# A change to a kernel

A Trainium2 kernel in raw Bass. Each change is traced through the code before it is run; then its result is given, and at the end why.

## The inputs

From the reference program:

~~~python
kernel_name = 'mk_seq_postln_d1_jaxref_r8_310f0e'
~~~

The reference program's inputs, by name, type and shape:

~~~text
L0_attn_x: float32 [16, 512, 128]
L0_attn_Wq: float32 [128, 128]
L0_attn_Wk: float32 [128, 128]
L0_attn_Wv: float32 [128, 128]
L0_attn_Wo: float32 [128, 128]
L0_attn_G1: float32 [128, 8]
L0_attn_G2: float32 [8, 128]
L0_attn_gamma: float32 [128]
L0_attn_beta: float32 [128]
L0_attn_theta: float32 [16, 1, 8]
L0_ffn_router_w: float32 [8, 128]
L0_ffn_rg: float32 [8, 128, 512]
L0_ffn_ru: float32 [8, 128, 512]
L0_ffn_rd: float32 [8, 512, 128]
L0_ffn_sg: float32 [128, 1024]
L0_ffn_su: float32 [128, 1024]
L0_ffn_sd: float32 [1024, 128]
~~~

## The kernel

This version passes the check below. Parts that the changes do not touch are left out, as marked.

~~~python
import concourse.bass as bass
from concourse import mybir
from contextlib import ExitStack
f32 = mybir.dt.float32
f32r = mybir.dt.float32r
bf16 = mybir.dt.bfloat16
i32 = mybir.dt.int32
u32 = mybir.dt.uint32
ALU = mybir.AluOpType
ACT = mybir.ActivationFunctionType
AX = mybir.AxisListType
P = 128
D = 128
B, S = 16, 512
NC = S // P
T = 64
NS = S // T - 1
H, HD = 16, 8
E, FR, FS = 8, 512, 1024
CAP = int(1.25 * B * S / E)
SLOTS = E * CAP
RW = D + 3
NT = B * S
# ... lines 24 to 27 left out
DIRECT = 10
EARLY = B - LATE
GROUPS = [(0, 4), (4, 4), (8, 2)]
EPS = 1e-5
EPS_RMS = 2.0 ** -23
FAR = 16384.0
TWO_PI = [6.28125, 0.0019350051879882812, 3.01991598e-07]
MAGIC = 12582912.0
PI_IN = 3.1415925
def build(nc, x, wqk, wvg, g1t, g2, wo, gamma, beta, theta, rwt, rg, ru, rd, sg, su, sd, out):
    x_v = x.rearrange("b (c p) d -> b p c d", p=P)
    out_v = out.rearrange("b (c p) d -> b p c d", p=P)
    ctx = ExitStack()
    with ctx:
        def sb(name, shape, dt=f32):
            return ctx.enter_context(nc.sbuf_tensor(name, shape, dt))
        def sem(name):
            return ctx.enter_context(nc.semaphore(name))
# ... lines 46 to 51 stand in the diff
        before = sb("before", [P, P], bf16)
        ones = sb("ones", [P, P], bf16)
        headmask = sb("headmask", [P, 2, 64])
        bits = sb("bits", [P, 8])
        cosine = sb("cosine", [P, 1])
        iota8 = sb("iota8", [P, 2 * NC, 8])
        eoff = sb("eoff", [P, NC, 8])
        minus_half = sb("minus_half", [P, 8])
        gam = sb("gam", [P, D])
        bet = sb("bet", [P, D])
        empty = sb("empty", [P, CT * RW])
        zeros = sb("zeros", [P, D])
        theta_s = sb("theta_s", [P, 2])
        phase = sb("phase", [P, 2])
        table = sb("table", [P, 2, S])
        rwt_s = sb("rwt_s", [P, E])
        wo_s = sb("wo_s", [P, D])
        xgT_hi = sb("xgT_hi", [P, 2, CAP], f32r)
        xgT_lo = sb("xgT_lo", [P, 2, CAP], f32r)
# ... lines 71 to 76 stand in the diff
        xb = sb("xb", [P, 2, NC, D])
# ... lines 78 to 83 stand in the diff
        Kt = sb("Kt", [P, 2, NC, 256])
        VP = sb("VP", [P, 2, NC, 512])
        EM = sb("EM", [P, 2, 2, 8, T])
        SM = sb("SM", [P, NS, 128])
        oT = sb("oT", [P, 2, S])
        th = sb("th", [P, 2, S])
        y2 = sb("y2", [P, NC, D])
        pos_n = y2[:].rearrange("p c d -> p (c d)")
        wv = sb("wv", [P, NC, D])
        s1 = sb("s1", [P, NC, D])
        before_f, g1t_s, g2_s = wv[:, 0], s1[0:8, 0], s1[0:8, 1]
        x1 = sb("x1", [P, 2, NC, RW])
        x1T = sb("x1T", [P, S])
        st = sb("st", [P, NC, 6])
        mv = sb("mv", [P, NC, 2])
        mv2 = sb("mv2", [P, NC, 2])
# ... lines 100 to 121 left out
        sf = sb("sf", [P, 2, S])
        xs = empty[:, 0:2 * S].rearrange("p (i c d) -> p i c d", i=2, c=NC)
# ... lines 124 to 129 left out
        wd = flat(KT)[:, 0:2 * FR].rearrange("p (e f d) -> p e f d", e=2, f=FR // P)
        he = sb("he", [P, 2, FR // P, S])
        sraw = [flat(he)[:, 0:FS], flat(he)[:, FS:2 * FS]]
        hs = flat(he).rearrange("p (f n) -> p f n", n=S)
        ac = flat(QM)[:, 0:NB * NC * P].rearrange("p (i c d) -> p i c d", i=NB, c=NC)
        x1t = sb("x1t", [P, 2, NC, D])
        expert = sb("expert", [P, 1])
        second = sb("second", [P, CT])
        share = sb("share", [P, 2, CT])
        goal_i = sb("goal_i", [P, 2, CT], i32)
        mv3 = sb("mv3", [P, NB, NC, 2])
        minus_mean = sb("minus_mean", [P, NB, NC])
        rs3 = sb("rs3", [P, NB, NC])
        shift = sb("shift", [P, NB, NC])
        EB2 = ctx.enter_context(nc.psum_tensor("energy_banks", [P, 2, 512], f32))
        banks = [ctx.enter_context(nc.psum_tensor(f"bank{i}", [P, 512], f32)) for i in range(6)]
# ... lines 146 to 152 stand in the diff
        pe_kt = sem("k_by_token")
        pe_E = sem("energies")
        pe_S = sem("state_summed")
        pe_av0 = sem("first_block_out")
        pe_av = sem("attention_out")
        pe_wo = sem("wo_projected")
        pe_x1T = sem("x1_transposed")
        pe_lg = sem("logits")
        pe_gt = sem("shared_gate")
        pe_up = sem("shared_up")
        pe_dn = sem("shared_down")
        a_x1h = sem("x1hi_ready"); v_x1l = sem("x1lo_ready"); a_sf = sem("shared_silu"); v_h = sem("shared_hidden"); v_xs = sem("shared_added")
        pe_pos = sem("positions")
        a_xhi = sem("xhi_ready"); a_silu = sem("silu_ready"); a_v = sem("v_ready"); a_th = sem("gate_ready")
        a_kt = sem("kt_ready"); a_out = sem("out_copied"); a_x1T = sem("x1T_ready"); a_tw = sem("route_tanh")
        v_xlo = sem("xlo_ready"); v_qk = sem("qk_turned"); v_mask = sem("energies_masked"); v_S = sem("state_masked")
        v_y = sem("gated"); v_bn = sem("stats"); v_ag = sem("moments"); v_ve = sem("variance_eps"); v_ln = sem("ln_steps")
        v_x1 = sem("x1_ready"); v_lg = sem("logits_copied"); v_rt = sem("route_steps"); v_M = sem("choices_ready")
        v_gap = sem("gap_ready"); v_slot = sem("slots_ready"); v_pos = sem("positions_read")
        v_e0 = sem("first_expert_noted"); v_tok = sem("tokens_noted")
        v_M2 = sem("mean_square_steps"); v_P = sem("slot_steps")
# ... lines 174 to 179 stand in the diff
        e_w = sem("e_weights_split"); s_ld = sem("shared_loaded"); s_w = sem("shared_split")
        e_ix = sem("e_goal_steps"); e_goal = sem("e_goals")
        e_sc = (sem("e_scattered_even"), sem("e_scattered_odd"))
        m_ld = [sem(f"m_loaded{i}") for i in range(NB)]; m_st = [sem(f"m_stored{i}") for i in range(NB)]
        m_x1 = (sem("x1_loaded_even"), sem("x1_loaded_odd")); m_x1T = sem("m_x1_transposed"); m_a = sem("m_x1T_ready")
        pe_again = sem("rows_turned_again")
        m_s = sem("m_shift"); sp_x1b = sem("x1_stored")
        m_bn = sem("m_stats"); m_ag = sem("m_moments"); m_ve = sem("m_variance_eps"); m_r = sem("m_rstd"); m_o = sem("m_normed")
        def need(eng, s, value):
            if value > 0:
                eng.wait_ge(s, value)
        def last(n):
            return min(n, B - 1)
        def within(b, lo, hi):
            return lo <= b <= hi
        def stage1(eng, step, blocks=range(-1, B)):
            for b in blocks:
                step(b, b % 2)
        def shared_turn(b):
# ... lines 199 to 204 stand in the diff
            return DIRECT + 2 <= b < B
        def position_bank(b):
            if no_ffn(b):
                return GB[:, 0:8 * NC]
            return SBK[:, P:P + 8 * NC]
        def stage2(eng, step):
            for e in range(E):
                step(e, e % 2)
        def stage3(eng, group):
            for g in range(LATE + 1):
                group(g)
        def late(i):
            return (B - 4, B - 3, B - 1)[i]
        SPARE, RELOADED, AGAIN = DIRECT, DIRECT + 1, DIRECT + 2
        def rows_stored(b):
            return sum(16 if k < DIRECT + 4 else 32 for k in range(DIRECT + 2, b + 1) if k != B)
# ... lines 221 to 229 left out
        def _(sp):
            sp.dma_start(xin[:, 0], x_v[0]).then_inc(ld_x, 16)
            sp.dma_start(sq[:, 0], wqk).then_inc(ld_q, 16)
            sp.dma_start(theta_s[:], theta).then_inc(ld_t, 16)
            for dst, src in [(g1t_s, g1t), (g2_s, g2), (sq[:, 1, 0:D], wvg)]:
                sp.dma_start(dst, src).then_inc(ld_g, 16)
            for dst, src in [(bet[:], beta.rearrange("(o d) -> o d", o=1).broadcast_to([P, D])), (wo_s[:], wo), (rwt_s[:], rwt),
                             (gam[:], gamma.rearrange("(o d) -> o d", o=1).broadcast_to([P, D]))]:
                sp.dma_start(dst, src).then_inc(ld_w, 16)
            sp.wait_ge(ld_x, 16)
            sp.dma_start(xin[:, 1], x_v[1]).then_inc(ld_x, 16)
            sp.dma_start(sraw[0], sg).then_inc(s_ld, 16)
            sp.dma_start(sraw[1], su).then_inc(s_ld, 16)
            sp.dma_start(sd_s[:], sd.rearrange("(f p) d -> p f d", p=P)).then_inc(s_ld, 16)
            sp.wait_ge(c_pool, 1)
            sp.sem_inc(xs_free, 2)
            def load_weights(e, par):
                sp.dma_start(wraw[:, par, 0], rg[e]).then_inc(e_ld, 16)
                sp.dma_start(wraw[:, par, 1], ru[e]).then_inc(e_ld, 16)
                sp.dma_start(wd[:, par], rd[e].rearrange("(f p) d -> p f d", p=P)).then_inc(e_ld, 16)
# ... lines 250 to 256 stand in the diff
                    need(sp, g_xb, b + 1)
                    sp.dma_start(xin[:, par], x_v[b + 2]).then_inc(ld_x, 16)
                if no_ffn(b) or b == B + 1:
                    need(sp, v_x1, 4 * (b - 1))
                    sp.dma_start(sum_b[b - 2].rearrange("p (c d) -> p c d", c=NC), x1[:, par, :, 0:D]).then_inc(sp_x1b, 16)
                    if b < DIRECT + 4:
                        sp.wait_ge(sp_x1b, rows_stored(b))
                        sp.dma_start(x1t[:, par].rearrange("p c d -> p (c d)"), sum_b[b - 2]).then_inc(m_x1[par], 16)
                    else:
                        n = [late(i) for i in range(LATE)].index(b - 2)
                        sp.dma_start(x1_d[n].rearrange("p (c d) -> p c d", c=NC), x1[:, par, :, 0:D]).then_inc(sp_x1b, 16)
                        sp.wait_ge(sp_x1b, rows_stored(b))
                def keep_sum(q, m):
                    need(sp, v_xs, q + 1)
                    sp.dma_start(sum_b[m], xs[:, q % 2].rearrange("p c d -> p (c d)")).then_inc(sp_x1, 16)
                    need(sp, sp_x1, 16 * (q + 1))
# ... lines 273 to 278 stand in the diff
                    need(sp, v_qk, 4 * b + 6)
                    for g2 in (0, 1):
                        need(sp, pe_E, 8 * b + 4 * g2 + 4)
                        for h in range(8):
                            rows = slice(16 * h, 16 * h + 16)
                            sp.dma_start(QM[rows, g2, :, :, h % 4].rearrange("p t c n -> p (t c) n"),
                                         QT[rows, 1 - par, g2].rearrange("p t (c n) -> p (t c) n", c=2)).then_inc(g_qm[g2], 16)
                if b == B:
                    sp.wait_ge(pe_av, 4 * B)
                    load_weights(0, 0)
                    keep_sum(SPARE, DIRECT)
                if b == B + 1:
                    keep_sum(RELOADED, DIRECT + 1)
                    sp.wait_ge(g_sc, P * (B + 1))
                    load_rows(0, 0)
                    sp.wait_ge(e_ldx, 16)
# ... lines 295 to 337 left out
        def _(gp):
# ... lines 339 to 344 left out
            g.iota(pos_n, [[1, S]], base=0, channel_multiplier=0,
# ... lines 346 to 363 left out
            for n, rows in ((13, slice(0, T)), (14, slice(T, P))):
                gp.wait_ge(c_pool, n)
                g.affine_select(out=causal[rows], in_=causal[rows], compare_op=ALU.is_ge, fill=0.0, base=0,
# ... lines 367 to 376 left out
            g.iota(x1[:, 0, :, D], [[1, NC]], base=-2 * S, channel_multiplier=NC,
                   allow_small_or_imprecise_dtypes=True).then_inc(c_pool, 1)
            g.iota(x1[:, 1, :, D], [[1, NC]], base=-S, channel_multiplier=NC,
                   allow_small_or_imprecise_dtypes=True).then_inc(c_pool, 1)
            g.memset(expert[:], 0.0).then_inc(c_pool, 1)
            gp.wait_ge(c_sin, 1)
# ... lines 383 to 425 left out
            def split(k, kp):
                for i in (0, 1):
                    need(gp, e_ld, 48 * (k + 1))
                    g.tensor_copy(we_hi[:, kp, i], wraw[:, kp, i]).then_inc(e_w, 1)
                    need(gp, e_w, 4 * k + 2 * i + 1)
                    g.tensor_tensor(we_lo[:, kp, i], wraw[:, kp, i], we_hi[:, kp, i].bitcast(f32),
# ... lines 432 to 446 left out
            stage2(gp, step)
            def group(g):
                for n in range(FIRST_JOB[g], FIRST_JOB[g] + len(JOBS[g])):
                    i = n % NB
                    need(gp, m_ve, 2 * (n + 1))
                    need(gp, m_o, 4 * (n - NB + 1))
                    nc.gpsimd.tensor_tensor(rs3[:, i], ve[:], minus_half[:, 0:NC], ALU.pow).then_inc(m_r, 1)
                    need(gp, m_r, n + 1)
                    nc.gpsimd.tensor_tensor(shift[:, i], minus_mean[:, i], rs3[:, i], ALU.mult).then_inc(m_s, 1)
            stage3(gp, group)
        @block.scalar
        def _(act):
            a = nc.scalar
            act.wait_ge(c_pool, 1)
            a.activation(warm[:], zeros[:, 0:1], ACT.Silu).then_inc(c_warm, 1)
            def clear(t, count):
# ... lines 463 to 470 stand in the diff
            def copy_out(b, c, par):
                need(act, pe_av, 4 * b + c + 1)
                need(act, pe_wo, b - 1)
                a.activation(oT[:, par, P * c:P * (c + 1)], OB[:, P * c:P * (c + 1)], ACT.Copy).then_inc(a_out, 1)
            def values(f, par, i):
                need(act, pe_vg, 2 * f + i + 1)
                need(act, pe_av, 4 * (f - 1))
                for c in (0, 1):
                    src = PB[i][:, 256 * c:256 * c + D].rearrange("p (j i d) -> p j i d", j=4, i=4)
                    a.activation(vp_view(par, 2 * i + c), src, ACT.Copy).then_inc(a_v, 1)
                need(act, v_y, f - 1)
                src = PB[i][:].rearrange("p (c n) -> p c n", c=2)[:, :, D:2 * D]
                dst = th[:, par].rearrange("p (c n) -> p c n", c=NC)[:, 2 * i:2 * i + 2]
                a.activation(dst, src, ACT.Tanh, scale=0.5).then_inc(a_th, 1)
            def shared_silu(b, f, q=None):
                q = shared_turn(b) if q is None else q
# ... lines 487 to 490 left out
            def step(b, par):
                f, fp = b + 1, 1 - par
                front, core = within(b, -1, 14), within(b, 0, B - 1)
                if front:
                    need(act, pe_xT, f + 1)
                    need(act, pe_vg, 2 * f)
                    a.activation(xhi[:, 0], PB[0][:], ACT.Copy).then_inc(a_xhi, 1)
                if b == -1:
                    clear(flat(QM)[:, 0:32 * P], 32 * P).then_inc(z_qm, 1)
                if within(b, 2, B - 1):
                    need(act, pe_x1T, b - 1)
                    a.activation(x1T[:], PB[1][:], ACT.Copy).then_inc(a_x1T, 1)
                if 2 <= b <= DIRECT + 2:
                    need(act, a_x1T, b - 1)
                    a.activation(xhi[:, 1], x1T[:], ACT.Copy).then_inc(a_x1h, 1)
                if within(b, 1, B - 1):
                    copy_out(b - 1, 3, 1 - par)
                if front:
                    silu(f, fp, 0)
                shared_silu(b, 0)
                if core:
                    copy_out(b, 0, par)
                shared_silu(b, 1)
                if front:
                    silu(f, fp, 1)
                if b == -1:
                    act.wait_ge(c_dve, 18)
                    a.activation(table[:], table[:], ACT.Sin).then_inc(c_sin, 1)
                    act.wait_ge(z_vp, 1)
                if b == 0:
                    act.wait_ge(c_pool, 22)
                shared_silu(b, 2)
# ... lines 523 to 529 stand in the diff
                if front:
                    values(f, fp, 0)
                    values(f, fp, 1)
                shared_silu(b, 5)
                if front:
                    for i in (0, 1):
                        need(act, pe_kt, 2 * f + i + 1)
                        need(act, pe_S, NS * (f - 1))
                        a.activation(Kt[:, fp, 2 * i:2 * i + 2], PB[i][:].rearrange("p (c n) -> p c n", c=2),
                                     ACT.Copy).then_inc(a_kt, 1)
                if core:
                    copy_out(b, 2, par)
                shared_silu(b, 6)
                if no_ffn(b):
                    shared_silu(b, spare_turn(b, 0), SPARE)
                    shared_silu(b, spare_turn(b, 1), SPARE)
                if within(b, 2, B - 1):
# ... lines 547 to 562 left out
            a.activation(x1T[:], PB[1][:], ACT.Copy).then_inc(a_x1T, 1)
            act.wait_ge(pe_again, 1)
            act.wait_ge(pe_up, 8 * RELOADED)
            a.activation(xhi[:, 1], OB[:], ACT.Copy).then_inc(a_x1h, 1)
# ... lines 567 to 570 left out
            a.activation(x1T[:], PB[1][:], ACT.Copy).then_inc(a_x1T, 1)
# ... lines 572 to 576 left out
            a.activation(xhi[:, 1], OB[:], ACT.Copy).then_inc(a_x1h, 1)
            for f in range(8):
                spread_silu(AGAIN, f)
            def split_late(r, n):
                need(act, m_x1T, n)
                a.activation(x1T[:], PB[1][:], ACT.Copy).then_inc(m_a, 1)
                need(act, m_a, n)
                need(act, pe_up, 8 * r)
                a.activation(xhi[:, 1], x1T[:], ACT.Copy).then_inc(a_x1h, 1)
            def step(e, par):
                def split(k, kp, groups):
                    for i in groups:
# ... lines 589 to 592 left out
                        a.activation(xgT_hi[:, kp, P * t0:P * (t0 + n)], PB[(3 * kp + i) % 2][:, 0:P * n],
                                     ACT.Copy).then_inc(e_hi, 1)
                def group(n):
                    for f in range(4):
# ... lines 597 to 600 left out
                        a.activation(sq[:, f % 2, 0:w], EB[f % 2][:, 0:w], ACT.Silu).then_inc(e_silu, 1)
# ... lines 602 to 645 left out
        def _(dve):
# ... lines 647 to 650 left out
            def link(ins):
                n_c[0] += 1
                ins.then_inc(c_dve, 1)
                dve.wait_ge(c_dve, n_c[0])
# ... lines 655 to 659 left out
            link(v.tensor_copy(wqk_hi, sq[:, 0]))
            link(v.tensor_tensor(wqk_lo, sq[:, 0], wqk_hi.bitcast(f32), ALU.subtract))
            dve.wait_ge(a_xhi, 1)
            v.tensor_tensor(xlo[:, 0], PB[0][:], xhi[:, 0].bitcast(f32), ALU.subtract).then_inc(v_xlo, 1)
            dve.wait_ge(ld_g, 3 * 16)
            dve.wait_ge(c_g, 1)
            link(v.tensor_copy(sq[:, 1, D:2 * D], PB[1][:, 0:D]))
            link(v.tensor_copy(wvg_hi, sq[:, 1, 0:2 * D]))
            link(v.tensor_tensor(wvg_lo, sq[:, 1, 0:2 * D], wvg_hi.bitcast(f32), ALU.subtract))
            dve.wait_ge(ld_t, 16)
            link(v.tensor_scalar(table[:, 0], pos_n, theta_s[:, 0:1], None, ALU.mult))
            link(v.tensor_scalar(table[:, 1], pos_n, theta_s[:, 1:2], None, ALU.mult))
            link(v.tensor_scalar(turns, table[:], 0.15915494309189535, phase[:, 0:1], ALU.mult, ALU.add))
            link(v.tensor_scalar(turns, turns, MAGIC, None, ALU.add))
            link(v.tensor_scalar(turns, turns, MAGIC, None, ALU.subtract))
            for part in TWO_PI:
                link(v.scalar_tensor_tensor(table[:], turns, -part, table[:], ALU.mult, ALU.add))
            link(v.tensor_scalar(table[:], table[:], phase[:, 1:2], PI_IN, ALU.add, ALU.min))
            link(v.tensor_scalar(table[:], table[:], -PI_IN, None, ALU.max))
            dve.wait_ge(c_pool, 21)
# ... lines 680 to 692 stand in the diff
            def mask(b, par, c, i):
                if within(b, 0, B - 1):
                    need(dve, pe_E, 8 * b + 2 * c + i + 1)
                    need(dve, pe_av, 4 * b + c - 1)
                    v.tensor_tensor(EM[:, c % 2, i], EB2[:, i].rearrange("p (h n) -> p h n", h=8),
                                    causal[:].unsqueeze(1).broadcast_to([P, 8, T]), ALU.mult).then_inc(v_mask, 1)
                    k = 2 * c + i
                    if k < NS:
                        need(dve, pe_S, NS * b + k + 1)
                        need(dve, pe_av, 4 * (b - 1) + (k + 1) // 2 + 1)
                        v.tensor_tensor(SM[:, k], SBK[:, 0:128], headmask[:].rearrange("p t n -> p (t n)"),
                                        ALU.mult).then_inc(v_S, 1)
            def shared_add(q, rows):
                need(dve, pe_dn, q + 1)
                need(dve, xs_free, q + 1)
                v.tensor_tensor(xs[:, q % 2], rows, UB[:].rearrange("p (c d) -> p c d", c=NC), ALU.add).then_inc(v_xs, 1)
            def shared_hidden(b, f, q=None):
                q = shared_turn(b) if q is None else q
                if q is not None:
                    n = 8 * q + f
                    need(dve, a_sf, n + 1)
                    need(dve, pe_up, n + 1)
                    if f == 0:
                        need(dve, pe_dn, q)
                    v.tensor_tensor(hs[:, f], sf[:, f % 2], UB[:], ALU.mult).then_inc(v_h, 1)
# ... lines 718 to 724 left out
            def scale_x1(b, buf):
# ... lines 726 to 731 left out
                v.tensor_scalar(x1[:, buf, :, D], x1[:, buf, :, D], 2.0 * S, None, ALU.add).then_inc(v_tok, 1)
            def gate_norm(b):
                need(dve, pe_wo, b)
                need(dve, a_th, 2 * b)
                v.scalar_tensor_tensor(y2[:].rearrange("p c d -> p (c d)"), th[:, (b - 1) % 2], 1.0, PB[0][:], ALU.add,
                                       ALU.mult).then_inc(v_y, 1)
                need(dve, v_y, b)
# ... lines 739 to 762 left out
            def copy_logits(b):
                need(dve, pe_lg, b - 1)
                v.tensor_copy(lg[:].rearrange("p c e -> p (c e)"), PB[1][:, 0:8 * NC]).then_inc(v_lg, 1)
            def two_best(b):
                R = 9 * (b - 2)
                need(dve, v_lg, b - 1)
# ... lines 769 to 804 left out
            def step(b, par):
                f, fp = b + 1, 1 - par
                front = within(b, -1, 14)
                back, route = within(b, 1, B), within(b, 2, B + 1)
                mask(b, par, 0, 0)
                if within(b, 0, 14):
                    need(dve, a_xhi, f + 1)
                    need(dve, pe_vg, 2 * f)
                    v.tensor_tensor(xlo[:, 0], PB[0][:], xhi[:, 0].bitcast(f32), ALU.subtract).then_inc(v_xlo, 1)
                mask(b, par, 0, 1)
                if no_ffn(b - 1):
                    scale_x1(b - 1, par)
                if 2 <= b <= DIRECT + 2:
                    need(dve, a_x1h, b - 1)
                    v.tensor_tensor(xlo[:, 1], x1T[:], xhi[:, 1].bitcast(f32), ALU.subtract).then_inc(v_x1l, 1)
                if shared_turn(b - 1) is not None:
                    shared_add(b - 3, x1[:, 1 - par, :, 0:D])
                mask(b, par, 1, 0)
# ... lines 823 to 829 stand in the diff
                mask(b, par, 2, 0)
                shared_hidden(b, 2)
                if route:
# ... lines 833 to 843 stand in the diff
                if back:
                    centre(b)
                    add_input(b)
                mask(b, par, 3, 0)
                if b == B - 1:
                    mask(b, par, 3, 1)
                shared_hidden(b, 5)
                if back:
                    second_moments(b)
                    if no_ffn(b) and b < B - 1:
                        mask(b, par, 3, 1)
                    mean_square(b)
# ... lines 856 to 861 stand in the diff
                    mask(b, par, 3, 1)
                shared_hidden(b, 6)
                if route:
                    slots(b, par)
                if back and not no_ffn(b):
                    scale_x1(b, 1 - par)
                shared_hidden(b, 7)
            stage1(dve, step)
            def spread_hidden(r, f):
                n = 8 * r + f
                need(dve, a_sf, n + 1)
                need(dve, pe_up, n + 1)
                if f == 0:
                    need(dve, pe_dn, r)
                v.tensor_tensor(hs[:, f], sf[:, f % 2], (UB[:], EB2[:, 1])[f % 2], ALU.mult).then_inc(v_h, 1)
            def rows_lo(r):
                need(dve, a_x1h, r + 1)
                v.tensor_tensor(xlo[:, 1], OB[:], xhi[:, 1].bitcast(f32), ALU.subtract).then_inc(v_x1l, 1)
# ... lines 880 to 911 left out
            def step(e, par):
# ... lines 913 to 925 left out
                def split(k, kp, groups):
                    for i in groups:
# ... lines 928 to 931 left out
                        cols = slice(P * t0, P * (t0 + n))
                        v.tensor_tensor(xgT_lo[:, kp, cols], PB[(3 * kp + i) % 2][:, 0:P * n],
                                        xgT_hi[:, kp, cols].bitcast(f32), ALU.subtract).then_inc(e_lo, 1)
                def group(n):
                    hp = (n + par) % 2
                    for f in range(4):
# ... lines 938 to 943 left out
                        v.tensor_tensor(he[:, hp, f, 0:w], sq[:, f % 2, 0:w], EB[2 + f % 2][:, 0:w],
                                        ALU.mult).then_inc(e_h, 1)
                def rows(n):
# ... lines 947 to 962 left out
                rows(0)
                group(2)
                rows(1)
                rows(2)
            stage2(dve, step)
            def group(g):
# ... lines 969 to 991 left out
                def split(n, r):
                    need(dve, a_x1h, r + 1)
                    v.tensor_tensor(xlo[:, 1], x1T[:], xhi[:, 1].bitcast(f32), ALU.subtract).then_inc(v_x1l, 1)
# ... lines 995 to 1020 left out
            stage3(dve, group)
        @block.tensor
        def _(pe):
            t = nc.tensor
            pe.wait_ge(c_id, 2)
            def three(dst, w_hi, w_lo, x_hi, x_lo):
                t.matmul(dst, w_hi, x_hi, start=True, stop=False)
                t.matmul(dst, w_hi, x_lo, start=False, stop=False)
                return t.matmul(dst, w_lo, x_hi, start=False, stop=True)
            def project(f, i):
                bank = i % 2
                if i == 0:
                    need(pe, a_xhi, f + 1)
                    need(pe, v_xlo, f + 1)
                elif i == 1:
                    need(pe, a_x1T, f - 2)
# ... lines 1037 to 1049 stand in the diff
                    need(pe, v_S, NS * b + 2 * c)
                    need(pe, v_mask, 8 * b + 2 * c + 2)
                else:
                    need(pe, v_S, NS * b + 2 * c + 1)
                    need(pe, pe_av0, 4 * b + c + 1)
                tok = slice(P * c + T * s, P * c + T * (s + 1))
                keys = slice(T * s, T * (s + 1))
                k = 2 * c + s
                for half in (0, 1):
                    if k > 0:
                        t.matmul(OB[T * half:T * half + T, tok], SM[:, k - 1, T * half:T * half + T],
                                 QT[:, par, c // 2, half, P * (c % 2) + T * s:P * (c % 2) + T * (s + 1)], start=True, stop=False)
                for i in range(4):
                    for j in range(4):
                        h = 4 * j + i
                        ins = t.matmul(OB[32 * j:32 * j + 32, tok], VP[keys, par, c, 32 * h:32 * h + 32],
                                       EM[keys, c % 2, h % 8 // 4, h // 8 * 4 + h % 4], start=(k == 0 and i == 0), stop=(i == 3))
                ins.then_inc((pe_av0, pe_av)[s], 1)
            def step(b, par):
                f, fp = b + 1, 1 - par
                front, core = within(b, -1, 14), within(b, 0, B - 1)
                back, route = within(b, 1, B), within(b, 2, B + 1)
                def energies(c):
                    if c == 0:
                        need(pe, v_qk, 4 * b + 4)
# ... lines 1075 to 1077 left out
                    for t2 in (0, 1):
                        for s in (0, 1):
                            tok = slice(T * s, T * (s + 1))
                            for r in (0, 1):
                                rows = slice(64 * r, 64 * r + 64)
                                ins = t.matmul(EB2[T * s:T * (s + 1), r, 256 * t2:256 * t2 + 256],
                                               KT[rows, par, t2, P * c + T * s:P * c + T * (s + 1)],
                                               QM[rows, c // 2, t2, c % 2, :, tok], start=True, stop=True)
                                if t2 == 1 and s == 1:
                                    ins.then_inc(pe_E, 1)
                def state(c, i):
# ... lines 1089 to 1091 left out
                    if k == 0:
                        need(pe, a_kt, 2 * b + 2)
                        need(pe, a_v, 4 * b + 4)
                        if b <= DIRECT + 2:
                            need(pe, v_pos, b)
                    need(pe, v_S, NS * b + k)
                    tok = slice(T * i, T * (i + 1))
# ... lines 1099 to 1103 left out
                def shared_pair(f, q=None):
                    q = shared_turn(b) if q is None else q
                    if q is None:
                        return
                    n = 8 * q + f
                    ff = slice(P * f, P * (f + 1))
                    if f == 0:
                        need(pe, a_x1h, q + 1)
                        need(pe, v_x1l, q + 1)
                        need(pe, s_w, 4)
                    if q == SPARE:
                        need(pe, v_pos, b)
                    need(pe, a_sf, n)
                    three(GB[:], ws_hi[:, 0, ff], ws_lo[:, 0, ff], xhi[:, 1], xlo[:, 1]).then_inc(pe_gt, 1)
                    need(pe, v_h, n)
                    if f == 0:
                        need(pe, v_xs, q)
                    three(UB[:], ws_hi[:, 1, ff], ws_lo[:, 1, ff], xhi[:, 1], xlo[:, 1]).then_inc(pe_up, 1)
# ... lines 1122 to 1132 left out
                def part(c, s):
# ... lines 1134 to 1139 left out
                    elif c == 0 and back:
# ... lines 1141 to 1143 left out
                if front:
                    need(pe, ld_x, 16 * (f + 1))
                    need(pe, a_kt, 2 * f)
                    for c in range(NC):
                        ins = t.transpose(PB[0][:, P * c:P * (c + 1)], xin[:, fp, c], ident[:])
                    ins.then_inc(pe_xT, 1)
                if b == -1:
                    pe.wait_ge(ld_g, 3 * 16)
                    t.matmul(PB[1][:, 0:D], g1t_s, g2_s, start=True, stop=True).then_inc(c_g, 1)
# ... lines 1153 to 1156 left out
                if b == -1:
                    pe.wait_ge(c_dve, 5)
                if front:
                    project(f, 0)
                if no_ffn(b):
                    turn_x1(b, par)
                part(1, 0)
                shared_pair(0)
                part(1, 1)
                shared_pair(1)
                if front:
                    project(f, 1)
                if back:
                    project_out(b)
                if route:
                    logits(b)
                part(2, 0)
# ... lines 1174 to 1192 stand in the diff
                    need(pe, v_qk, 4 * f + 4)
                    for i in (0, 1):
                        need(pe, a_v, 4 * f + 2 * i + 2)
                        need(pe, a_th, 2 * f + i + 1)
                        for c in (0, 1):
                            for half in (0, 1):
                                ins = t.transpose(PB[i][:, 256 * c + P * half:256 * c + P * half + P],
                                                  KT[:, fp, half, P * (2 * i + c):P * (2 * i + c + 1)], ident[:])
                        ins.then_inc(pe_kt, 1)
                part(3, 1)
                if no_ffn(b):
                    shared_pair(spare_turn(b, 0), SPARE)
                    shared_pair(spare_turn(b, 1), SPARE)
                if route:
                    positions(b)
                shared_pair(6)
                shared_pair(7)
            def turn_x1(b, par):
                need(pe, v_x1, 4 * (b - 1))
                need(pe, a_kt, 2 * last(b) + 2)
                need(pe, v_lg, b - 2)
                for c in range(NC):
                    ins = t.transpose(PB[1][:, P * c:P * (c + 1)], x1[:, par, c, 0:D], ident[:])
# ... lines 1216 to 1222 stand in the diff
                for c in range(NC):
                    ins = t.matmul(PB[0][:, P * c:P * (c + 1)], oT[:, (b - 1) % 2, P * c:P * (c + 1)], wo_s[:],
                                   start=True, stop=True)
# ... lines 1226 to 1232 stand in the diff
            def positions(b):
                need(pe, v_M, 6 * (b - 2) + 3)
                need(pe, v_S, NS * (last(b) + 1))
                if no_ffn(b):
                    need(pe, a_sf, 8 * SPARE + spare_turn(b, 1) + 1)
                o = position_bank(b)
                t.matmul(o.rearrange("p (c e) -> p c e", c=NC), ones[:], seen[:].unsqueeze(1).broadcast_to([P, NC, 8]),
                         start=True, stop=False)
                mf = mb[:].rearrange("p c e -> p (c e)")
                for k in (1, 2, 3):
                    t.matmul(o[:, 8 * k:8 * NC], ones[:], mf[:, 0:8 * (NC - k)], start=False, stop=False,
                             skip_group_check=True)
                t.matmul(o, before[:], mf, start=False, stop=True).then_inc(pe_pos, 1)
            def three_r(dst, tok):
                t.matmul(dst, xhi[:, 0, tok], wvg_hi, start=True, stop=False)
                t.matmul(dst, xhi[:, 0, tok], wvg_lo, start=False, stop=False)
                return t.matmul(dst, xlo[:, 0, tok], wvg_hi, start=False, stop=True)
# ... lines 1250 to 1253 left out
            def spread_pair(r, f):
                n = 8 * r + f
                ff = slice(P * f, P * (f + 1))
# ... lines 1257 to 1262 left out
                three((GB[:], EB2[:, 0])[f % 2], ws_hi[:, 0, ff], ws_lo[:, 0, ff], xhi[:, 1], xlo[:, 1]).then_inc(pe_gt, 1)
# ... lines 1264 to 1266 left out
                three((UB[:], EB2[:, 1])[f % 2], ws_hi[:, 1, ff], ws_lo[:, 1, ff], xhi[:, 1], xlo[:, 1]).then_inc(pe_up, 1)
# ... lines 1268 to 1277 left out
            def turn_again(k, rows):
                need(pe, a_x1h, RELOADED + k)
                need(pe, v_x1l, RELOADED + k)
                for c in range(NC):
                    ins = t.transpose(OB[:, P * c:P * (c + 1)], rows[:, c, 0:D], ident[:])
# ... lines 1283 to 1307 left out
            def turn_late(n):
                need(pe, m_x1[1 - n % 2], 16 * ((n + 1) // 2 + 1))
                for c in range(NC):
                    ins = t.transpose(PB[1][:, P * c:P * (c + 1)], x1t[:, 1 - n % 2, c], ident[:])
                ins.then_inc(m_x1T, 1)
            def step(e, par):
                def turn_rows(k, kp, groups):
                    need(pe, e_ldx, 16 * (k + 1))
                    for i in groups:
                        t0, n = GROUPS[i]
                        bank = (3 * kp + i) % 2
                        need(pe, e_lo, 3 * k + i - 1)
                        for c in range(n):
                            ins = t.transpose(PB[bank][:, P * c:P * (c + 1)], xg[:, kp, t0 + c, 0:D], ident[:])
                        ins.then_inc(e_xT, 1)
                def gate_up(n):
                    cols = slice(P * GROUPS[n][0], P * (GROUPS[n][0] + GROUPS[n][1]))
# ... lines 1325 to 1328 left out
                    for f in range(4):
                        need(pe, e_h, 12 * e + 4 * n + f - 1)
                        ff = slice(P * f, P * (f + 1))
                        for gu in (0, 1):
                            if e == 0 and n == 0 and f == 1 and gu == 1:
                                pe.wait_ge(v_xs, EARLY)
                            three(EB[2 * gu + f % 2][:, 0:w], we_hi[:, par, gu, ff], we_lo[:, par, gu, ff],
                                  xgT_hi[:, par, cols], xgT_lo[:, par, cols]).then_inc((e_gt, e_gu)[gu], 1)
# ... lines 1337 to 1364 left out
            def group(g):
# ... lines 1366 to 1370 left out
                for f in range(8):
                    n = 8 * r + f
                    ff = slice(P * f, P * (f + 1))
                    need(pe, a_sf, n - 1)
                    three((GB[:], EB2[:, 0])[f % 2], ws_hi[:, 0, ff], ws_lo[:, 0, ff], xhi[:, 1], xlo[:, 1]).then_inc(pe_gt, 1)
# ... lines 1376 to 1378 left out
                    three((UB[:], EB2[:, 1])[f % 2], ws_hi[:, 1, ff], ws_lo[:, 1, ff], xhi[:, 1], xlo[:, 1]).then_inc(pe_up, 1)
# ... lines 1380 to 1390 left out
def kernel(**inputs):
# ... lines 1392 to 1397 left out
    def doubled(w):
        w = w.reshape(D, 2, H // 2, 1, HD)
        return _np.broadcast_to(w, (D, 2, H // 2, 2, HD)).reshape(D, 2 * P)
    theta = _np.broadcast_to(d["theta"].reshape(2, H // 2, 1, HD), (2, H // 2, 2, HD)).reshape(2, P).T
# ... lines 1402 to 1408 left out
    args = [nc.dram_tensor(k, v.shape, _mybir.dt.from_np(v.dtype), kind="ExternalInput").ap() for k, v in arrays.items()]
    args.append(nc.dram_tensor("out_x", (B, S, D), _mybir.dt.float32, kind="ExternalOutput").ap())
# ... lines 1411 to 1413 left out
~~~

## The check

Each version is built for the chip and then run in the instruction-level simulator with its race detector on. The run must end, and the outputs must be finite and agree with the reference within bounds. A version can fail by a data race, a semaphore race, a deadlock, NaN or inf, wrong values, a read of memory that it has not written, or a refusal by the build. The simulator fills memory that was never written with NaN and refuses most reads of bytes that still belong to an earlier tile.

## Change 1, to the kernel above

~~~diff
--- before.py
+++ after.py
@@ -46,6 +46,7 @@
         xg_d = nc.dram_tensor("dispatched_rows", [SLOTS, RW], f32, kind="Internal").ap()
         sum_d = nc.dram_tensor("summed_rows", [NT, D], f32, kind="Internal").ap()
         sum_b = sum_d.rearrange("(b p c) d -> b p (c d)", b=B, p=P)
+        qk_d = nc.dram_tensor("qk_rows", [2, 2 * P, S], f32, kind="Internal").ap()
         x1_d = nc.dram_tensor("x1_rows", [LATE, P, NC * D], f32, kind="Internal").ap()
         ident = sb("ident", [P, P])
         causal = sb("causal", [P, T])
@@ -71,6 +72,7 @@
         we_hi = sb("we_hi", [P, 2, 2, FR], f32r)
         we_lo = sb("we_lo", [P, 2, 2, FR], f32r)
         wqk_hi, wqk_lo = we_hi[:, 1, 0], we_lo[:, 1, 0]
+        once_hi, once_lo = we_hi[:, 1, 1, 2 * D:4 * D], we_lo[:, 1, 1, 2 * D:4 * D]
         wvg_hi, wvg_lo = we_hi[:, 1, 1, 0:2 * D], we_lo[:, 1, 1, 0:2 * D]
         warm = sb("warm", [P, 1])
         xin = sb("xin", [P, 2, NC, D])
@@ -78,6 +80,7 @@
         xhi = xgT_hi[:, 1, 0:2 * S].rearrange("p (i n) -> p i n", i=2)
         xlo = xgT_lo[:, 1, 0:2 * S].rearrange("p (i n) -> p i n", i=2)
         sq = sb("sq", [P, 2, S])
+        dq = sb("dq", [P, 2, 2, S])
         QT = sb("QT", [P, 2, 2, 2, 2 * P])
         KT = sb("KT", [P, 2, 2, S])
         QM = sb("QM", [P, 2, 2, 2, 4, P])
@@ -146,7 +149,7 @@
         PB, OB, SBK, GB, UB = banks[0:2], banks[2], banks[3], banks[4], banks[5]
         EB = [EB2[:, 0], EB2[:, 1], GB, UB]
         ld_w = sem("weights_loaded"); ld_q = sem("wqk_loaded"); ld_g = sem("wv_g1_g2_loaded"); ld_t = sem("theta_loaded"); z_vp = sem("values_cleared"); z_qm = sem("q_by_head_cleared"); ld_x = sem("x_loaded"); c_pool = sem("pool_constants"); c_id = sem("identity")
-        c_dve = sem("dve_constants"); c_sin = sem("table_ready"); c_g = sem("g1g2_product"); c_warm = sem("act_table_warm")
+        c_dve = sem("dve_constants"); c_sin = sem("table_ready"); c_g = sem("g1g2_product"); c_warm = sem("act_table_warm"); c_once = sem("single_projections")
         pe_xT = sem("x_transposed")
         pe_qk = sem("qk_projected")
         pe_vg = sem("vg_projected")
@@ -174,6 +177,7 @@
         g_xb = sem("x_beta"); g_r1 = sem("rstd1"); g_r2 = sem("rstd2")
         g_sc = sem("rows_dispatched")
         g_qm = (sem("q_by_head_first"), sem("q_by_head_second"))
+        st_qk = sem("qk_stored"); d_qk = (sem("q_doubled"), sem("k_doubled"))
         sp_x1 = sem("sums_stored"); xs_free = sem("sums_kept")
         e_ld = sem("expert_weights_loaded"); e_ldx = sem("expert_rows_loaded"); e_xT = sem("e_transposed"); e_gt = sem("e_gate"); e_gu = sem("e_up"); e_dn = sem("e_down")
         e_hi = sem("e_xhi"); e_lo = sem("e_xlo"); e_silu = sem("e_silu"); e_h = sem("e_hidden"); e_y = sem("e_copied")
@@ -199,6 +203,9 @@
             if 2 <= b < DIRECT + 2:
                 return b - 2
             return None
+        ONCE = range(3, DIRECT + 2)
+        def projections(f):
+            return 4 * f - 2 * len([k for k in ONCE if k < f])
         def spare_turn(b, k):
             return 2 * (b - DIRECT - 2) + k
         def no_ffn(b):
@@ -250,7 +257,17 @@
             def load_rows(e, par):
                 sp.dma_start(xg[:, par], xg_r[e]).then_inc(e_ldx, 16)
             xg_r = xg_d.rearrange("(e p j) d -> e p j d", e=E, p=P)
+            def double(f, kind):
+                n = ONCE.index(f)
+                sp.wait_ge(a_silu, projections(f) + kind + 1)
+                for rows in (0, 1):
+                    sp.dma_start(qk_d[kind].rearrange("(h i d) n -> i h d n", i=2, d=8)[rows], sq[:, kind]).then_inc(st_qk, 16)
+                sp.wait_ge(st_qk, 64 * n + 32 * kind + 32)
+                need(sp, v_qk, 4 * (f - 1) + 2 * kind + 2)
+                sp.dma_start(dq[:, kind], qk_d[kind].rearrange("(t p) n -> p t n", p=P)).then_inc(d_qk[kind], 16)
             def step(b, par):
+                if b + 1 in ONCE:
+                    double(b + 1, 0)
                 if within(b, 0, 13):
                     need(sp, ld_x, 16 * (b + 2))
                     need(sp, pe_xT, b + 1)
@@ -273,6 +290,8 @@
                     sp.sem_inc(xs_free, 1)
                 if shared_turn(b - 1) is not None:
                     keep_sum(shared_turn(b - 1), shared_turn(b - 1))
+                if b + 1 in ONCE:
+                    double(b + 1, 1)
                 if within(b, -1, 14):
                     if b == -1:
                         sp.wait_ge(z_qm, 1)
@@ -463,8 +482,10 @@
                 return a.activation(t.rearrange("p (a n) -> p a n", n=P), zeros[:].unsqueeze(1).broadcast_to([P, count // P, P]), ACT.Copy)
             clear(VP[:, 0].rearrange("p c n -> p (c n)"), 4 * 512).then_inc(z_vp, 1)
             def silu(f, par, i):
-                need(act, pe_qk, 4 * f + i + 1)
+                need(act, pe_qk, projections(f) + i + 1)
                 need(act, v_qk, 4 * f + i - 1)
+                if f - 1 in ONCE:
+                    need(act, st_qk, 64 * ONCE.index(f - 1) + 32 * i + 32)
                 if f == 0 and i == 1:
                     act.wait_ge(c_dve, 8)
                 a.activation(sq[:, i % 2], PB[i % 2][:], ACT.Silu).then_inc(a_silu, 1)
@@ -523,7 +544,7 @@
                 if core:
                     copy_out(b, 1, par)
                 shared_silu(b, 3)
-                if front:
+                if front and f not in ONCE:
                     silu(f, fp, 2)
                     silu(f, fp, 3)
                 shared_silu(b, 4)
@@ -680,13 +701,16 @@
             link(v.tensor_copy(before[:], before_f))
             def turn(f, fp, i):
                 dst = QT[:, fp, :, i] if i < 2 else KT[:, fp, i % 2]
-                need(dve, a_silu, 4 * f + i + 1)
+                if f in ONCE:
+                    need(dve, d_qk[i // 2], 16 * (ONCE.index(f) + 1))
+                else:
+                    need(dve, a_silu, projections(f) + i + 1)
                 if i == 0 and f == 0:
                     dve.wait_ge(c_sin, 1)
                 need(dve, pe_av, 4 * (f - 1))
                 if i < 2:
                     need(dve, g_qm[1], P * (f - 1))
-                activated, angles = sq[:, i % 2], table[:, i % 2]
+                activated, angles = (dq[:, i // 2] if f in ONCE else sq)[:, i % 2], table[:, i % 2]
                 if i < 2:
                     activated, angles = (z.rearrange("p (g n) -> p g n", g=2) for z in (activated, angles))
                 v.tensor_tensor(dst, activated, angles, ALU.mult).then_inc(v_qk, 1)
@@ -823,7 +847,7 @@
                 shared_hidden(b, 0)
                 mask(b, par, 1, 1)
                 shared_hidden(b, 1)
-                if front:
+                if front and f not in ONCE:
                     turn(f, fp, 0)
                 if back:
                     gate_norm(b)
@@ -833,11 +857,18 @@
                     copy_logits(b)
                 mask(b, par, 2, 1)
                 shared_hidden(b, 3)
-                if front:
+                if f in ONCE:
+                    turn(f, fp, 0)
+                    turn(f, fp, 1)
+                    shared_hidden(b, 4)
+                    turn(f, fp, 2)
+                    turn(f, fp, 3)
+                elif front:
                     turn(f, fp, 1)
                     turn(f, fp, 2)
                     turn(f, fp, 3)
-                shared_hidden(b, 4)
+                if f not in ONCE:
+                    shared_hidden(b, 4)
                 if route:
                     two_best(b)
                     choices(b, par)
@@ -856,6 +887,10 @@
                 if no_ffn(b):
                     shared_hidden(b, spare_turn(b, 0), SPARE)
                     shared_hidden(b, spare_turn(b, 1), SPARE)
+                if b == 0:
+                    for to, of in ((once_hi, wqk_hi), (once_lo, wqk_lo)):
+                        v.tensor_copy(to.rearrange("p (h d) -> p h d", d=HD),
+                                      of.bitcast(f32).rearrange("p (h k d) -> p h k d", k=2, d=HD)[:, :, 0]).then_inc(c_once, 1)
                 if route:
                     read_positions(b)
                 if not no_ffn(b):
@@ -1037,13 +1072,17 @@
                     if f == 0:
                         pe.wait_ge(c_dve, 6)
                 elif i == 2:
-                    need(pe, a_silu, 4 * f + 1)
+                    need(pe, a_silu, projections(f) + 1)
                     need(pe, v_y, f - 1)
                 else:
-                    need(pe, a_silu, 4 * f + 2)
+                    need(pe, a_silu, projections(f) + 2)
                     need(pe, v_lg, f - 2)
-                cols = slice(P * i, P * (i + 1))
-                three(PB[bank][:], wqk_hi[:, cols], wqk_lo[:, cols], xhi[:, 0], xlo[:, 0]).then_inc(pe_qk, 1)
+                if f in ONCE:
+                    pe.wait_ge(c_once, 2)
+                    hi, lo = once_hi[:, P * i:P * (i + 1)], once_lo[:, P * i:P * (i + 1)]
+                else:
+                    hi, lo = wqk_hi[:, P * i:P * (i + 1)], wqk_lo[:, P * i:P * (i + 1)]
+                three(PB[bank][:], hi, lo, xhi[:, 0], xlo[:, 0]).then_inc(pe_qk, 1)
             def attend(b, par, c, s):
                 if s == 0:
                     need(pe, a_out, 4 * b + c)
@@ -1174,19 +1213,24 @@
                 shared_pair(2)
                 part(2, 1)
                 shared_pair(3)
-                if front:
+                if front and f not in ONCE:
                     project(f, 2)
                     project(f, 3)
-                shared_pair(4)
+                if f not in ONCE:
+                    shared_pair(4)
                 if front:
                     for i in (0, 1):
-                        need(pe, a_silu, 4 * f + 3 + i)
+                        need(pe, a_silu, projections(f + 1) - 1 + i)
+                        if f in ONCE:
+                            need(pe, (v_y, v_lg)[i], f - 1 - i)
                         if f == 0:
                             pe.wait_ge(c_dve, 8)
                         for c in (0, 1):
                             tok = slice(P * (2 * i + c), P * (2 * i + c + 1))
                             ins = three_r(PB[i][:, 256 * c:256 * c + 256], tok)
                         ins.then_inc(pe_vg, 1)
+                if f in ONCE:
+                    shared_pair(4)
                 part(3, 0)
                 shared_pair(5)
                 if front:
@@ -1216,7 +1260,7 @@
                 ins.then_inc(pe_x1T, 1)
             def project_out(b):
                 need(pe, a_out, 4 * b)
-                need(pe, a_silu, 4 * last(b + 1) + 1)
+                need(pe, a_silu, projections(last(b + 1)) + 1)
                 need(pe, v_y, b - 1)
                 if b == 1:
                     pe.wait_ge(ld_w, 4 * 16)
@@ -1226,7 +1270,7 @@
                 ins.then_inc(pe_wo, 1)
             def logits(b):
                 need(pe, a_x1T, b - 1)
-                need(pe, a_silu, 4 * last(b + 1) + 2)
+                need(pe, a_silu, projections(last(b + 1)) + 2)
                 for c in range(NC):
                     ins = t.matmul(PB[1][:, 8 * c:8 * c + 8], x1T[:, P * c:P * (c + 1)], rwt_s[:], start=True, stop=True)
                 ins.then_inc(pe_lg, 1)
~~~

### Trace

1. Hunks in order.
- New DRAM `qk_d` [2,256,512].
- `once_hi/once_lo` alias `we_hi/we_lo[:,1,1,256:512]`.
- New SBUF `dq` [P,2,2,512].
- Semaphores `c_once`, `st_qk`, `d_qk`.
- `ONCE` = 3..11 and `projections`.
- SP `double` is called twice per step.
- ACT `silu` counts change and gain an `st_qk` wait; silus 2 and 3 are skipped for f in ONCE.
- DVE `turn` takes its source and wait from `dq`, and the order of `turn`, `gate_norm` and `shared_hidden(b, 4)` changes.
- DVE copies at b == 0 fill the `once` columns.
- PE `project`, the value/gate matmuls, `shared_pair(4)`, `project_out` and `logits` change in counts or order; PB[0] and PB[1] are touched.

2. Counts. `projections(3)`=12, `projections(4)`=14, `projections(11)`=28, `projections(12)`=30, `projections(15)`=42. Blocks 0..2 give 12 projections, 3..11 give 18 (total 30), 12..14 give 12 (total 42). The real increments of `pe_qk` and `a_silu` match, since `project` and `silu` 2 and 3 are skipped under the same condition. `v_qk` stays at 4 per block, because all four turns still run.

3. Layout. `wqk` columns are (kind, t, h, k, d), with k the duplicate. `"p (h k d) -> p h k d"` over 512 columns gives h=32, and index 0 keeps 256 columns: 128 of q, then 128 of k. Project i=1 is therefore k, landing in PB[1] and `sq[:, 1]`. Source row 8·h+d goes to DRAM rows 16·h+8·i+d for both i, and `"(t p) n -> p t n"` reads row 128·t+p. That is the doubled order. `turn` 0..3 picks (kind 0, t 0), (0,1), (1,0), (1,1), with `table[:, i % 2]` by half as before. The values agree.

4. Is `once` written before it is read? DVE copies at step b=0, after `wqk_hi/lo` were linked through `c_dve`. PE first reads at f=3, behind `pe.wait_ge(c_once, 2)`. The operands are SBUF on VectorE, 32 runs of 8, which is legal. Columns 256:512 sit beside `wvg_hi` in the same row; `split` refills the whole row for an odd expert, after the last vg, if its hidden wait covers vg. Any other alias of those columns would be in left-out lines.

5. Can `silu` overwrite `sq` while it is being stored? For f=4, i=0 it waits `st_qk` ≥ 32, and for i=1 ≥ 64. For f=12 the index is 8, so 544 and 576, the latter being all 9·64. SP waits for 64n+32 before it issues kind 1, so kind 1 increments cannot stand in for kind 0. The Trainium skill says only the full count means the data landed; each wait takes the full total. For f=3, `v_qk` ≥ 11 and 12 cover turns 2 and 3 of block 2, which read `sq`. Closed.

6. Can stores of f overwrite `qk_d` while the load of f-1 reads it? The store follows `a_silu`, and `silu(f,0)` waits `v_qk` ≥ 4f-1, so `turn(f-1,2)` has finished. That turn waited on `d_qk[1]`, and turn 0 on `d_qk[0]`, so both loads had landed. The load itself follows the `st_qk` wait, on SP. The write to `dq[:, kind]` waits `v_qk` ≥ 4(f-1)+2·kind+2, exactly the two turns reading that kind. `dq` is never read before `d_qk` reaches 16(n+1). Closed.

7. PSUM. With projections 2 and 3 gone, vg overwrites PB[0] and PB[1] directly. PB[0] held `project(f,0)`, then `project_out(b)`; PB[1] held `project(f,1)`, then the logits. The waits are `a_silu` ≥ projections(f)+1+i and `(v_y, v_lg)[i]` ≥ f-1-i, so v_y ≥ b and v_lg ≥ b-1: exactly `gate_norm(b)` and `copy_logits(b)`. `projections(f+1)-1+i` equals projections(f)+1+i in ONCE and projections(f)+3+i otherwise. No bank is shared with a reader.

8. Could the new order deadlock among PE, ACT and DVE? ACT runs `shared_silu(b,4)` before `values`. PE issues vg first, which needs silu 0 and 1, `gate_norm` and `copy_logits`, all earlier on their queues. `shared_pair(4)` then needs `shared_hidden(3)`, before the turns on DVE. `shared_hidden(b,4)` waits on `shared_pair(4)`, which no turn precedes on PE. The K transposes come later and need `v_qk` 4f+4, which needs turns 2 and 3. No cycle here.

9. SP is now inside the step's chain. `double(f,0)` waits on `silu(f,0)`, whose x row was loaded a step before. Between the two calls stand `need(sp, g_xb, b + 1)` and `keep_sum(b-3)`. The latter waits on `shared_add`, which precedes the turns on DVE, and `xs_free` is two ahead. If GpSimd produced `g_xb` of this step only after statistics later than the turns, a cycle would follow. Its step body is left out, so nothing shown makes that so. The QM copies come after `double(f,1)` and wait `v_qk` 4f+2; turns 0 and 1 need only `double(f,0)`.

10. Legality. The store pairs a [16,8,512] DRAM view with a [128,512] SBUF source: equal element count and order, different shape. Other copies in the kernel match shapes by `rearrange`, and the Trainium skill does not say that they must. The source partitions are plain dim 0, so the partition rule is kept. `dq` adds 8192 bytes per partition; many tiles and aliases are left out, so the total cannot be formed.

11. Weighing. The printed waits close every new access. The riskiest is reuse of `qk_d` across blocks, closed by `need(act, v_qk, 4 * f + i - 1)` through the `d_qk` waits. What remains is build refusal over the store's shapes or space, and the hidden GpSimd order. The forecast is a pass.

Verdict before the run: it passes the check (chance of passing: 68 in 100).

### Result

The version deadlocked.

~~~text
DeadlockException: Deadlock detected!
simulate(): machine quiescent with 42 timeline(s) still parked — deadlock:
  core 0 I-11461: parked on SemWait { wait: SyncWait { sync_type: semaphore, id: 135, ant_name: Some("silu_ready"), wait_mode: sem_ge_imm, wait_value: Some(33), wait_reg: None }, receive_overhead_ns: 29 }
  core 0 I-1150: parked on SemWait { wait: SyncWait { sync_type: semaphore, id: 149, ant_name: Some("variance_eps"), wait_mode: sem_ge_imm, wait_value: Some(22), wait_re
~~~

## Trying a fix

The message parks one timeline on `silu_ready` (`a_silu`) at 33 and another on `variance_eps` (`v_ve`) at 22; it is cut there. `projections(12)` is 30, so 33 is `silu(12, 0, 2)`-type work: the third activation of block 12, read by `turn(12, 0, 2)` and the first value projection. Block 12 is outside `ONCE`, so its `silu` runs for i = 0 to 3, while `f - 1 = 11` is inside it. The added wait `64 * 8 + 32 * i + 32` gives 544, 576, 608 and 640, but nine blocks of four stores at 16 raise `st_qk` only to 576. The scalar engine stops at i = 2; statistics of step 11 likely follow the stalled turn. The wait must cover only the stored kinds, i = 0 and 1; raising the increments would be false signalling.

~~~diff
--- before.py
+++ after.py
@@ -485,5 +485,5 @@
                 need(act, pe_qk, projections(f) + i + 1)
                 need(act, v_qk, 4 * f + i - 1)
-                if f - 1 in ONCE:
+                if f - 1 in ONCE and i < 2:
                     need(act, st_qk, 64 * ONCE.index(f - 1) + 32 * i + 32)
                 if f == 0 and i == 1:
~~~

Block 12 now waits for 544 and 576, both reachable, before its first two writes to `sq`; i = 2 and 3 follow on the same engine and keep their `v_qk` waits. Blocks 4 to 11 are unchanged, since they call only i = 0 and 1. The remaining risk is an old `4 * f` or `4 * B` count of projections in a left-out line, above all in the expert weight split, or a fault after block 12. A pass is the likelier result. Chance of passing: 85 in 100.

The patched version passed the check.

The run confirms that `and i < 2` cures the deadlock; it was not run on a chip. It gives up no overlap or part of the change. By the code, the whole `st_qk` wait could go: `need(act, v_qk, 4 * f + i - 1)` already follows both loads, hence the stores. "read by" is false of the value projection, which waits to reuse `PB[0]`. The forecast's doubts about the weight split guessed at left-out lines.

## Why change 1 failed

A wait for at least a count passes only if increments that do not themselves depend on that wait can reach the count. Here `if f - 1 in ONCE:` tests the previous block, while `if front and f not in ONCE:` tests the current one, so the first block after the range meets both. Before the change the activations of this block waited only on `pe_qk` and `v_qk`, four increments a block. A chip would be harmed as well, since by the code the semaphore can never reach 608; not run there.

The trace in hindsight. Step 5 went wrong. It computed "544 and 576, the latter being all 9·64" for f=12 and stopped at `i` = 0 and 1, although step 2 had already counted four projections each for blocks 12 to 14.

Step 8 searched only for a cycle among the engines and concluded "No cycle here"; a wait above a semaphore's final total hangs without one. Step 9 looked for the hang in SP and `g_xb`, which is not where it arose. Step 11 weighed whether the waits close every access, and not whether each can be met. The patched version passed, so the doubts about shapes, space and the hidden GpSimd order did not come true.

To carry over. When a change adds a wait whose value depends on the loop index and the call's argument, evaluate it for every index and argument that reach it, above all at the edges of a special range, and compare it with the count that the increments not held back by that wait can reach. A value above the semaphore's final total can never be met.
